# A change to a kernel

A Trainium2 kernel in raw Bass. Each change is traced through the code before it is run; then its result is given, and at the end why.

## The inputs

From the reference program:

~~~python
kernel_name = 'mk_gnn_preln_d2_gnn_r8_b4b69a'
~~~

The reference program's inputs, by name, type and shape:

~~~text
x: float32 [12500, 128]
src: int32 [200000]
dst: int32 [200000]
edge_type_460: int32 [200000]
L0_gnn_Wn_w: float32 [128, 128]
L0_gnn_Wn_b: float32 [128]
L0_gnn_Wg_w: float32 [128, 128]
L0_gnn_Wg_b: float32 [128]
L0_gnn_Wa_w: float32 [128, 128]
L0_gnn_Wa_b: float32 [128]
L1_gnn_emb_rel: float32 [460, 128]
L1_gnn_attn_fc_w: float32 [128, 384]
L1_gnn_attn_fc2_w: float32 [1, 128]
L1_gnn_loop_weight: float32 [128, 128]
~~~

## The kernel

This version passes the check below. Parts that the changes do not touch are left out, as marked.

~~~python
from contextlib import ExitStack
import concourse.bass as bass
from concourse import mybir
F32 = mybir.dt.float32
BF16 = mybir.dt.bfloat16
I32 = mybir.dt.int32
ALU = mybir.AluOpType
ACT = mybir.ActivationFunctionType
AX = mybir.AxisListType.X
P = 128
NODES, D = 12500, 128
EDGES = 200000
# ... lines 13 to 17 left out
BLOCKS = -(-(CHUNKS + TILES) // P)
ROWS = BLOCKS * P
ITEMS = ROWS
W = 4
# ... lines 22 to 33 left out
SRC_HI, SRC_LO, LANES = 13, 8, 8
G = 7
# ... lines 36 to 42 left out
STACK = 3 * HIGHS
PACK = 16384
S = 16
QUAD = 4
# ... lines 47 to 50 left out
def wait(eng, sem, value):
    if isinstance(value, int) and value <= 0:
        return
    eng.wait_ge(sem, value)
# ... lines 55 to 58 left out
class Core:
# ... lines 60 to 69 left out
    def sem(self, name):
        if self.cleared is not None:
            self.cleared.append(self.nc.alloc_semaphore(name=name))
            return self.cleared[-1]
        return self.ctx.enter_context(self.nc.semaphore(name))
# ... lines 75 to 80 left out
def bc(ap, shape):
    return ap.to_broadcast(shape)
def stage_constants(nc, k):
    with ExitStack() as ctx:
        c = Core(nc, ctx)
        zeroed, made = c.sem("c_zeroed"), c.sem("c_made")
# ... lines 87 to 102 left out
        def _(dve):
            dve.memset(k.ones[:], 1.0)
# ... lines 105 to 110 left out
def stage_load(nc, k, src, dst, typ):
    with ExitStack() as ctx:
# ... lines 113 to 120 left out
        ready, loaded, flat_in, fallen, counted = (
            c.sem("l_" + s) for s in ("ready", "loaded", "flat_in", "fallen", "counted"))
# ... lines 123 to 127 left out
        def _(sp):
            sp.dma_start(flat[:], dst.rearrange("(p j) -> p j", j=run)).then_inc(flat_in, 16)
            sp.wait_ge(ready, 4)
# ... lines 131 to 142 left out
        def _(dve):
            for n, pad in enumerate((PAD_NODE, PAD_NODE, 0)):
                dve.memset(k.raw[:, n, full, :], pad).then_inc(ready, 1)
            dve.memset(follower[:], NODES_P).then_inc(ready, 1)
# ... lines 147 to 156 left out
        def _(pe):
            pe.wait_ge(fallen, 4)
            pe.matmul(total[:, 0:1], k.ones[:], fell[:], start=True, stop=True).then_inc(counted, 1)
def stage_sort(nc, k):
    with ExitStack() as ctx:
# ... lines 162 to 179 left out
        for turn in range(2):
            with ExitStack() as inner:
                q = Core(nc, inner, clears=True)
                (rows_made, turned, taken, digits, hots, counted, link, ranked, placed, landed, loaded, read,
                 turns) = (q.sem(f"r{turn}_" + s) for s in (
                     "rows_made", "turned", "taken", "digits", "hots", "counted", "link", "ranked", "placed", "landed",
# ... lines 186 to 188 left out
                def _(dve):
# ... lines 190 to 193 left out
                    dve.wait_ge(taken, 3 * BLOCKS)
                    dve.tensor_scalar(digit_i[:], record[:, :, 1], 7 if turn else P - 1, None,
                                      ALU.arith_shift_right if turn else ALU.bitwise_and).then_inc(digits, 1)
# ... lines 197 to 231 left out
                def _(pe):
                    pe.wait_ge(rows_made, 1)
                    for m in range(3 * BLOCKS):
                        n, b = divmod(m, BLOCKS)
                        if m >= 2:
                            pe.wait_ge(taken, m - 1)
# ... lines 238 to 251 left out
                def _(act):
                    for m in range(3 * BLOCKS):
                        n, b = divmod(m, BLOCKS)
                        act.wait_ge(turned, m + 1)
                        act.copy(record[:, b * P:(b + 1) * P, n], psT[:, m % 2, 0:P]).then_inc(taken, 1)
# ... lines 257 to 272 left out
def stage_edges(nc, k, x):
    with ExitStack() as ctx:
# ... lines 275 to 279 left out
        turn = spare_rows[:, 3 * ROWS:6 * ROWS].rearrange("p (n b f) -> p n b f", n=3, b=BLOCKS)
# ... lines 281 to 300 left out
        x_in = [c.sem("e_x_in0"), c.sem("e_x_in1")]
        rated, cleared, tail_in, varied, rooted = (c.sem("e_" + n) for n in ("rated", "cleared", "tail_in", "varied", "rooted"))
# ... lines 303 to 306 left out
        link, packs, dsts, stored, counts, totalled, tiled, chunked, numbered, gathered = (
            c.sem("e_" + n) for n in ("link", "packs", "dsts", "stored", "counts", "totalled", "tiled", "chunked",
                                      "numbered", "gathered"))
        highs, locals_, lows, srcs, turns, done, copied, kept, tiles_out, tiles_in = (
            c.sem("e_" + n) for n in ("highs", "locals", "lows", "srcs", "turns", "done", "copied", "kept", "tiles_out",
# ... lines 312 to 340 left out
        def _(dve):
# ... lines 342 to 351 left out
            link_up(dve.tensor_tensor(below[:], bc(first_tile[:].unsqueeze(1), [P, TILES, BLOCKS]),
                                      bc(k.iota[:, 0:TILES].unsqueeze(2), [P, TILES, BLOCKS]), ALU.is_le))
# ... lines 354 to 359 left out
            link_up(dve.tensor_tensor(below2[:], bc(last[:].unsqueeze(1), [P, BLOCKS, TILES]),
                                      bc(item_no[:].unsqueeze(2), [P, BLOCKS, TILES]), ALU.is_le))
# ... lines 362 to 390 left out
            link_up(dve.tensor_tensor(turn[:, 2], item[:, 1], bc(tile_node[:].unsqueeze(2), [P, BLOCKS, P]),
# ... lines 392 to 394 left out
            dve.tensor_copy(highb[:, 1], turn[:, 2]).then_inc(locals_, 1)
            link_up(dve.tensor_scalar(digit[:, 1], packed[:], PACK - 1, None, ALU.bitwise_and))
            link_up(dve.tensor_copy(item[:, 0], digit[:, 1]))
            link_up(dve.tensor_scalar(mask[:], turn[:, 2], 0.0, None, ALU.is_ge))
            link_up(dve.scalar_tensor_tensor(mask[:], turn[:, 2], float(P), mask[:], ALU.is_lt, ALU.mult))
            wide = bc(spare[:].unsqueeze(1), [P, BLOCKS, P])
            link_up(dve.tensor_tensor(item[:, 0], item[:, 0], wide, ALU.subtract))
            link_up(dve.tensor_tensor(item[:, 0], item[:, 0], mask[:], ALU.mult))
            dve.tensor_tensor(turn[:, 1], item[:, 0], wide, ALU.add).then_inc(srcs, 1)
            link_up(dve.tensor_scalar(packed[:], packed[:], 14, None, ALU.arith_shift_right))
            link_up(dve.tensor_scalar(packed[:], packed[:], LOWS - 1, None, ALU.bitwise_and))
            dve.tensor_copy(turn[:, 0], packed[:]).then_inc(lows, 1)
# ... lines 407 to 410 left out
        def _(pe):
            pe.wait_ge(counts, 1)
            pe.matmul(totals[:, 0:TILES], k.ones[:], count[:], start=True, stop=True).then_inc(totalled, 1)
# ... lines 414 to 416 left out
            for q, (f, b0) in enumerate(quads):
# ... lines 418 to 423 left out
                for b in range(b0, min(b0 + 4, BLOCKS)):
                    mm = pe.transpose(turned[:, q % 6, b - b0, :], turn[:, f, b, :], k.ident[:])
                mm.then_inc(turns, 1)
        @block.scalar
        def _(act):
            act.wait_ge(k.zeroed, 1)
            act.dma_start(k.table_d[SPOTS:SPOTS + PG * ALIGN, :].rearrange("(q p j) d -> p q (j d)", p=P, j=2),
                          bc(k.zero[:].unsqueeze(1), [P, PG, 2 * WIDE])).then_inc(k.emptied, 16)
# ... lines 432 to 446 left out
            act.copy(tile_rows[:], totals[0:BLOCKS, P:2 * P]).then_inc(copied, 1)
# ... lines 448 to 451 left out
            for q, (f, b0) in enumerate(quads):
# ... lines 453 to 455 left out
                act.copy(place[:, b0 * P:(b0 + m) * P], turned[:, q % 6, 0:m, :]).then_inc(done, 1)
def stage_buckets(nc, k, w):
    with ExitStack() as ctx:
# ... lines 459 to 463 left out
        M = SRC_HI * LANES
# ... lines 465 to 494 left out
        link, hots, counted, summed, turned, copied, numbered, wts, bias_in, biased = (
            c.sem("b_" + n) for n in ("link", "hots", "counted", "summed", "turned", "copied", "numbered", "wts", "bias_in",
# ... lines 497 to 504 left out
        def _(dve):
# ... lines 506 to 525 left out
            link_up(dve.scalar_tensor_tensor(k.skip.rearrange("p (c b) -> p c b", b=BANKED),
                                             k.cols[:, 1].rearrange("p (c b) -> p c b", b=BANKED), float(NODES_P),
                                             bc(lane_row[:].unsqueeze(1), [P, ITEMS // BANKED, BANKED]), ALU.is_ge, ALU.mult))
# ... lines 529 to 536 left out
            dve.tensor_tensor(k.biases[:, 1], k.biases[:, 1], k.biases[:, 2], ALU.add).then_inc(biased, 1)
            dve.wait_ge(counted, 1)
            found = ps[0:M, 0:PARTS * SRC_LO * LANES].rearrange("p (v c) -> p v c", c=LANES)
            link_up(dve.tensor_tensor(lanes[0:M], found, bc(same_lane[0:M].unsqueeze(1), [M, PARTS * SRC_LO, LANES]), ALU.mult))
            link_up(dve.tensor_reduce(lane_sum[0:M], lanes[0:M], AX, ALU.add))
            for n in range(PARTS):
                link_up(dve.tensor_tensor(spread[0:M, n], bc(lane_sum[0:M, n * SRC_LO:(n + 1) * SRC_LO].unsqueeze(1), [M, SRC_HI, SRC_LO]),
                                          bc(same_hi[0:M].unsqueeze(2), [M, SRC_HI, SRC_LO]), ALU.mult))
# ... lines 545 to 556 left out
            for n in range(PARTS):
                link_up(dve.tensor_tensor(passed[:], bc(upto[:, n].unsqueeze(1), [P, PB, TILES]),
                                          bc(pair_no[:].unsqueeze(2), [P, PB, TILES]), ALU.is_le))
# ... lines 560 to 570 left out
        def _(pe):
            pe.wait_ge(hots, SRC_HI + SRC_LO)
            for j in range(CALLS):
                at = slice(j * LANES, (j + 1) * LANES)
                n, at_part = divmod(j, CALLS // PARTS)
                mm = pe.matmul(ps[0:M, n * SRC_LO * LANES:(n + 1) * SRC_LO * LANES], hi_hot[:, j].rearrange("p h c -> p (h c)"),
                               lo_hot[:, :, at], start=(at_part == 0), stop=(at_part == CALLS // PARTS - 1))
            mm.then_inc(counted, 1)
            pe.wait_ge(link, marks["spread"])
            pe.matmul(ps_total[:, 0:PARTS * SRC_HI * SRC_LO], k.ones[0:M], spread[0:M].rearrange("p r h v -> p (r h v)"),
                      start=True, stop=True).then_inc(summed, 1)
            pe.wait_ge(link, marks["tile"])
            pe.transpose(ps_tile[0:2 * PARTS * PB, 0:P], pair_rows[:].rearrange("p a r b -> p (a r b)"), k.ident[:]).then_inc(turned, 1)
        @block.scalar
        def _(act):
            act.wait_ge(turned, 1)
            act.copy(k.pair_lines, ps_tile[0:2 * PARTS * PB, 0:P]).then_inc(copied, 1)
        @block.sync
        def _(sp):
            for n, name in enumerate(("L0_gnn_Wa_w", "L0_gnn_Wn_w")):
                sp.dma_start(k.mix[:, n, :], w[name]).then_inc(wts, 16)
            for n, name in enumerate(("L0_gnn_Wa_b", "L0_gnn_Wn_b", "L0_gnn_Wg_b")):
                sp.dma_start(k.biases[:, n, :], w[name].partition_broadcast(P)).then_inc(bias_in, 16)
            sp.wait_ge(wts, 32)
def stage_messages0(nc, k, x):
    with ExitStack() as ctx:
        c = Core(nc, ctx)
        RING = 4
        wide = c.sb("m_wide", [P, RING, W * P], BF16)
        member = c.sb("m_member", [P, 2, W, P])
        BOTH = TILES + LOWS
        hot = c.sb("m_hot", [P, 2, W, BOTH], BF16)
        chosen = c.sb("m_chosen", [P, W, BOTH])
        spot = c.sb("m_spot", [P, W])
        place = c.sb("m_place", [P, RING, W], I32)
        rows = c.sb("m_rows", [P, RING, W, WIDE])
        high = c.sb("m_high", [STACK, RING, W * P], BF16)
        pick = c.sb("m_pick", [STACK, 2, W * P], BF16)
        back = c.sb("m_back", [P, RING, PG, 2 * WIDE])
        match = c.sb("m_match", [P, 2, 2 * PG, P])
        ps_rows = c.ps("m_ps_rows", [P, 2, W, D])
        ps_both = c.ps("m_ps_both", [P, 2, 512])
        both = ps_both[:, :, 0:W * BOTH].rearrange("p s (w t) -> p s w t", w=W)
        ps_count = c.ps("m_ps_count", [P, 512])
        ps_sum = c.ps("m_ps_sum", [P, 2, 512])
        ps_flip = c.ps("m_ps_flip", [P, FOUR, P])
        ps_mix = ps_sum[:].rearrange("p s (t n d) -> p (s t) n d", t=2, n=2)
        spare = k.rows[:].rearrange("p t d -> p (t d)")
        def fours(at, n):
            return spare[:, at * FOUR * D:(at + n) * FOUR * D].rearrange("p (s t d) -> p s t d", s=n, t=FOUR)
        xq, hidden, hiddenT, gate, pre = (fours(*a) for a in ((0, 4), (4, 4), (8, 2), (10, 2), (12, 4)))
# ... lines 622 to 629 stand in the diff
        chunks = back[:].rearrange("p r q (j d) -> p r (q j) d", j=2)
        wide_in = [c.sem(f"m_wide_in{r}") for r in range(RING)]
        members, hots, picks, ranked, read, spots, places, types, masked, summed, rowed, counted = (
            c.sem("m_" + s) for s in ("members", "hots", "picks", "ranked", "read", "spots", "places", "types", "masked",
                                      "summed", "rowed", "counted"))
        based = c.sem("m_based")
        landed = [c.sem(f"m_landed{r}") for r in range(RING)]
        turns = c.sem("m_turns")
        back_in = [c.sem(f"m_back_in{r}") for r in range(RING)]
        filled, distances, matches, extras, totals, added, emptied = (
            c.sem("m_" + s) for s in ("filled", "distances", "matches", "extras", "totals", "added", "emptied"))
        block = ctx.enter_context(nc.Block())
        GS = ITEMS // W
        STEPS = GS // RING
        PER = STEPS // PARTS
        assert STEPS * W * RING == ITEMS and PER * PARTS == STEPS
        LAG = PER + 1
        SUMS = STEPS
        LATE = STEPS - LAG
        MINE = 3
        x_rows = x[0:FULL4 * FOUR * P, :].rearrange("(g t p) d -> g p t d", p=P, t=FOUR)
        pre_rows = k.pre_d[0:FULL4 * FOUR * P, :].rearrange("(g t p) d -> g p t d", p=P, t=FOUR)
        pre_last = k.pre_d[FULL4 * FOUR * P:, :].rearrange("(t p) d -> p t d", p=P)
        dsts = k.item_dst_d.rearrange("(g t) e -> g (t e)", t=W)
        highs = k.item_high_d.rearrange("(g t) e -> g (t e)", t=W)
        def items(g):
            return bass.ds(g * W, W)
        def pairs(h):
            return bass.ds(h * PG, PG)
        tile_of = k.pair_row[0:1, 0].rearrange("a r p -> a (r p)")
        row_of = k.pair_row[0:1, 1].rearrange("a r (g q) -> a (r g) q", q=PG)
        LEAD = 4
        UP = FOURS - FULL4
        assert W == FOUR and TILES - FULL4 * FOUR == 2 and FOURS < RING * PER
        def some(q):
            return FOUR if not isinstance(q, int) or q < FULL4 else TILES - FULL4 * FOUR
        def there(q):
            return not isinstance(q, int) or 0 <= q < FOURS
        def nodes_of(q):
            return bass.ds(q * FOUR, some(q))
        def in_front(slot):
            for g in range(-LEAD, 0):
# ... lines 672 to 675 left out
        def _(sp):
            sp.wait_ge(k.emptied, 16)
            for end in load_numbers(nc, mybir.EngineType.SP, k.end_at[:], SPOTS - 2 * ALIGN):
                sp.dma_start(k.table_d[bass.ds(end, 2 * ALIGN), :].rearrange("(q p j) d -> p q (j d)", p=P, j=2),
                             bc(k.zero[:].unsqueeze(1), [P, 2, 2 * WIDE])).then_inc(ended, 16)
# ... lines 681 to 698 left out
            def keep(g, r, i):
                q = g
                if there(q):
                    sp.wait_ge(pres, q + 1)
                    t = some(q)
                    view = pre_rows if t == FOUR else pre_last
                    sp.dma_start(group(view, q) if t == FOUR else view, pre[:, r, 0:t]).then_inc(pre_out[r], 16)
            def zeros():
                sp.wait_ge(ended, 16 * PARTS)
                for a in range(POOLED, TILES, 14):
                    for end in load_numbers(nc, mybir.EngineType.SP, k.fill_at[0:1, a:a + 14], SPOTS - ALIGN):
                        sp.dma_start(k.table_d[bass.ds(end, ALIGN), :].rearrange("(p j) d -> p (j d)", j=2),
                                     k.zero[:]).then_inc(begun, 16)
# ... lines 712 to 738 left out
            sp.dma_start(k.pair_d.rearrange("(b p) -> b p", p=P), k.pair_lines).then_inc(rows_out, 16)
            sp.wait_ge(rows_out, 16)
            for n in range(2):
                sp.dma_start(k.pair_row[:, n], k.pair_d.rearrange("(a n r p) -> a n r p", a=1, n=2, r=PARTS)[:, n, :, 0:PAIRS]
                             ).then_inc(rows_in, 16)
            run(ENDED, CLEARS, 0, True, False)
            run(CLEARS, PER, 0, False, False)
            sp.wait_ge(rows_in, 32)
# ... lines 747 to 764 left out
        @block.vector
        def _(dve):
            def matrices(g, r, i):
                s = r % 2
                wait(dve, summed, g - 1)
                dve.wait_ge(wide_in[r], 32 * (i + 1))
                dve.tensor_scalar(member[:, s].rearrange("p w e -> p (w e)"), wide[:, r], k.iota_p[:, 0:1], None,
                                  ALU.is_equal).then_inc(members, 1)
                dve.tensor_tensor(hot[:, s, :, 0:TILES], bc(k.iota[:, 0:TILES].unsqueeze(1), [P, W, TILES]),
                                  bc(k.src_tile[:, items(g)].unsqueeze(2), [P, W, TILES]), ALU.is_equal).then_inc(hots, 1)
                dve.tensor_tensor(hot[:, s, :, TILES:], bc(k.iota[:, 0:LOWS].unsqueeze(1), [P, W, LOWS]),
                                  bc(k.cols[:, 0, items(g)].unsqueeze(2), [P, W, LOWS]), ALU.is_equal).then_inc(hots, 1)
                wait(dve, ranked, g - 1)
                dve.tensor_scalar(pick[:, s], high[:, r], k.type_row[:, 0:1], None, ALU.is_equal).then_inc(picks, 1)
            def results(g, r, i):
                s = r % 2
                dve.wait_ge(ranked, g + 1)
                wait(dve, types, g)
                dve.wait_ge(hots, 2 * g + 2)
                dve.tensor_tensor(chosen[:], hot[:, s], both[:, s], ALU.mult).then_inc(read, 1)
                dve.wait_ge(read, g + 1)
                dve.tensor_reduce(spot[:], chosen[:, :, 0:TILES], AX, ALU.add).then_inc(spots, 1)
                dve.tensor_reduce(k.z_type[:, items(g)], chosen[:, :, TILES:], AX, ALU.add).then_inc(types, 1)
                dve.wait_ge(spots, g + 1)
                wait(dve, landed[r], 16 * W * i)
                dve.tensor_tensor(place[:, r], spot[:], k.skip[:, items(g)], ALU.add).then_inc(places, 1)
            def move_on(g, s, n):
                dve.wait_ge(counted, g + 1)
                wait(dve, ranked, g)
                dve.tensor_tensor(k.base[:, 1 - s], k.base[:, s], ps_count[:, 0:TILES], ALU.add).then_inc(based, 1)
            def begin(n):
                wait(dve, based, RING * PER * n + n)
                dve.tensor_copy(k.base[:, 0], k.begin[:, n]).then_inc(based, 1)
            def choose(i, r):
                h = RING * i + r
                dve.wait_ge(back_in[r], 16 * (i + 1))
                wait(dve, totals, PG * (h - 1))
                dve.tensor_tensor(match[:, r % 2, 0:MINE], bc(chunks[:, r, 0:MINE, D].unsqueeze(2), [P, MINE, P]),
                                  bc(k.iota[:].unsqueeze(1), [P, MINE, P]), ALU.is_equal).then_inc(extras, 1)
            def add(h, s):
                tiles = load_numbers(nc, mybir.EngineType.DVE, tile_of[:, pairs(h)], TILES - 1)
                dve.wait_ge(totals, PG * (h + 1))
                for q in range(PG):
# ... lines 808 to 823 stand in the diff
                    dve.wait_ge(opened, q + 1)
# ... lines 825 to 831 stand in the diff
                    matrices(g, r, i)
                    if makes:
                        slot(g, r, i)
                    h = RING * (i - LAG) + r
                    if sums:
                        choose(i - LAG, r)
                    if sums and not (isinstance(h, int) and h < 2):
                        add(h - 2, r % 2)
                    if not (isinstance(g, int) and g == 0):
                        results(g - 1, (r - 1) % RING, i if r else i - 1)
                    move_on(g, r % 2, n)
            dve.memset(x_last, 0.0).then_inc(blank, 1)
            begin(0)
            in_front(slot)
            step(0, 0, False, True)
            with dve.Fori(1, MADE + 1) as i:
                step(i, 0, False, True)
            for i in range(MADE + 1, ENDED):
                step(i, 0, False, True)
            with dve.Fori(ENDED, PER) as i:
                step(i, 0, False)
            for r in range(RING):
                dve.wait_ge(pre_out[r], 16 * len(range(r, FOURS, RING)))
            dve.wait_ge(ready, FOURS)
            dve.wait_ge(rows_out, 16)
            dve.memset(k.rows[:], 0.0).then_inc(emptied, 1)
            dve.wait_ge(emptied, 1)
            dve.wait_ge(rows_in, 32)
            for n in range(1, PARTS):
                begin(n)
                step(PER * n, n, n >= 2)
                if n == 1:
                    step(PER * n + 1, n, True)
                with dve.Fori(PER * n + 1 + (n == 1), PER * (n + 1)) as i:
                    step(i, n, True)
            results(GS - 1, RING - 1, STEPS - 1)
            dve.wait_ge(types, GS)
            dve.wait_ge(places, GS)
            dve.tensor_scalar(k.skip, k.skip, 1.0, LOW, ALU.min, ALU.mult).then_inc(masked, 1)
            dve.wait_ge(masked, 1)
            dve.tensor_tensor(k.z_type[:], k.skip, k.z_type[:], ALU.add).then_inc(masked, 1)
            with dve.Fori(LATE, SUMS) as i:
                for r in range(RING):
# ... lines 875 to 877 left out
            add(RING * SUMS - 1, 1)
        @block.tensor
        def _(pe):
            def count(g, s, n):
                pe.wait_ge(hots, 2 * g + 1)
                pe.wait_ge(based, g + n + 1)
                for t in range(W):
                    mm = pe.matmul(ps_count[:, 0:TILES], k.allb[:], hot[:, s, t, 0:TILES], start=(t == 0), stop=(t == W - 1))
                mm.then_inc(counted, 1)
            def before(g, s):
                rank = both[:, s, :, 0:TILES]
                pe.matmul(rank, k.ident[:], bc(k.base[:, s].unsqueeze(1), [P, W, TILES]), start=True, stop=False)
                for t in range(W - 1):
                    pe.matmul(rank[:, t + 1:W], k.allb[:], bc(hot[:, s, t, 0:TILES].unsqueeze(1), [P, W - 1 - t, TILES]),
                              start=False, stop=False)
                for t in range(W):
                    mm = pe.matmul(rank[:, t], k.upper[:], hot[:, s, t, 0:TILES], start=False, stop=(t == W - 1))
                mm.then_inc(ranked, 1)
            def product(g, s, makes):
                tiles = load_numbers(nc, mybir.EngineType.PE, k.tile_row[0:1, items(g)], TILES - 1)
                pe.wait_ge(members, g + 1)
                if makes:
                    pe.wait_ge(ready, min(g + 1, FOURS) if isinstance(g, int) else g + 1)
                wait(pe, rowed, g - 1)
                for t in range(W):
                    mm = pe.matmul(ps_rows[:, s, t, :], member[:, s, t, :],
                                   k.u[:, bass.ds(tiles[t], 1), :].squeeze(1), start=True, stop=True)
                mm.then_inc(summed, 1)
            def kinds(g, s):
                pe.wait_ge(picks, g + 1)
                wait(pe, read, g - 1)
                for t in range(W):
                    pe.matmul(both[:, s, t, TILES:], pick[:, s, t * P:(t + 1) * P], k.type_table[:], start=True, stop=True)
            def sum_up(h, r):
                pe.wait_ge(matches, h + 1)
                pe.wait_ge(extras, h + 1)
                wait(pe, added, PG * (h - 1))
                for q in range(PG):
                    for j in range(2):
                        mm = pe.matmul(total[:, r % 2, q], match[:, r % 2, 2 * q + j], chunks[:, r, 2 * q + j, 0:D],
                                       start=(j == 0), stop=(j == 1))
                    mm.then_inc(totals, 1)
            def mix(q, r):
# ... lines 921 to 928 stand in the diff
                    pe.wait_ge(scaled, q + 1)
                    wait(pe, taken, q)
                    for t in range(some(q)):
                        mm = pe.transpose(ps_flip[:, t, :], hidden[:, r, t, :], k.ident[:])
                    mm.then_inc(flipped, 1)
            def slot(g, r, i):
                mix(g + 2, (r + 2) % RING)
                flip(g + 3, (r + 3) % RING)
            def step(i, n, sums, makes=False):
                for r in range(RING):
                    g = RING * i + r
                    if makes:
                        slot(g, r, i)
                    count(g, r % 2, n)
                    product(g, r % 2, makes)
                    kinds(g, r % 2)
                    before(g, r % 2)
                    h = RING * (i - LAG) + r
                    if sums and not (isinstance(h, int) and h == 0):
                        sum_up(h - 1, (r - 1) % RING)
            in_front(slot)
            step(0, 0, False, True)
            with pe.Fori(1, MADE + 1) as i:
                step(i, 0, False, True)
            for i in range(MADE + 1, ENDED):
                step(i, 0, False, True)
            with pe.Fori(ENDED, PER) as i:
                step(i, 0, False)
            pe.wait_ge(pres, FOURS)
            for n in range(1, PARTS):
                step(PER * n, n, n >= 2)
                if n == 1:
                    step(PER * n + 1, n, True)
                with pe.Fori(PER * n + 1 + (n == 1), PER * (n + 1)) as i:
                    step(i, n, True)
            with pe.Fori(LATE, SUMS) as i:
                for r in range(RING):
                    sum_up(RING * i + r - 1, (r - 1) % RING)
            sum_up(RING * SUMS - 1, RING - 1)
        @block.scalar
        def _(act):
            def send(i, r):
                g = RING * i + r
                wait(act, landed[r], 16 * W * i)
                act.wait_ge(summed, g + 1)
                act.copy(rows[:, r, :, 0:D], ps_rows[:, r % 2])
                act.copy(rows[:, r, :, D], k.src_low[:, items(g)]).then_inc(rowed, 1)
            def choose(i, r, a):
                h = RING * i + r
                act.wait_ge(back_in[r], 16 * (i + 1))
                wait(act, totals, PG * (h - 1))
                for n in range(a, 2 * PG):
                    op = act.activation(match[:, r % 2, n], k.iota[:], ACT.Abs, scale=-1.0, bias=chunks[:, r, n, D:D + 1])
                op.then_inc(distances, 1)
                act.wait_ge(distances, h + 1)
                act.activation(match[:, r % 2, a:2 * PG], match[:, r % 2, a:2 * PG], ACT.Relu, scale=-1.0,
                               bias=k.ones[:, 0:1]).then_inc(matches, 1)
            def fetch_x(q, r):
                if there(q) and some(q) == FOUR:
                    wait(act, scaled, q - RING + 1)
                    act.dma_start(xq[:, r], group(x_rows, q)).then_inc(x_in[r], 16)
            def scale(q, r, turn):
                if there(q):
                    full = some(q) == FOUR
                    act.wait_ge(x_in[r] if full else last_in, 16 * (turn + 1) if full else 32)
                    wait(act, ready, q - RING + 1)
                    for t in range(some(q)):
                        at = bass.ds(q * FOUR + t, 1)
                        op = act.activation(hidden[:, r, t], xq[:, r, t] if full else x_last[:, t], ACT.Relu,
                                            scale=k.rate[:, 0, at], bias=k.rate[:, 1, at])
                    op.then_inc(scaled, 1)
            def take(q, r):
                if there(q):
# ... lines 1002 to 1017 stand in the diff
                    if makes:
                        slot(RING * i + r, r, i, True)
                    else:
                        send(i, r)
                    if sums:
                        choose(i - LAG, r, MINE)
            for q in range(RING):
                fetch_x(q, q)
            act.wait_ge(blank, 1)
            at = FULL4 * FOUR * P
            act.dma_start(x_last[:, 0], x[at:at + P, :]).then_inc(last_in, 16)
            act.dma_start(x_last[0:NODES - at - P, 1], x[at + P:NODES, :]).then_inc(last_in, 16)
            in_front(slot)
            step(0, False, True)
            with act.Fori(1, MADE + 1) as i:
                step(i, False, True)
            for i in range(MADE + 1, ENDED):
                step(i, False, True)
            with act.Fori(ENDED, PER) as i:
                step(i, False)
            for n in range(1, PARTS):
                step(PER * n, n >= 2)
                if n == 1:
                    step(PER * n + 1, True)
                with act.Fori(PER * n + 1 + (n == 1), PER * (n + 1)) as i:
                    step(i, True)
            with act.Fori(LATE, SUMS) as i:
                for r in range(RING):
                    choose(i, r, MINE)
        @block.gpsimd
        def _(pool):
            def step(i):
                for r in range(RING):
                    g = RING * i + r
                    pool.wait_ge(places, g + 1)
                    pool.wait_ge(rowed, g + 1)
                    pool.sem_inc(turns, 1)
                    for t in range(W):
                        pool.indirect_dma_start(k.table_d[:], bass.IndirectOffsetOnAxis(place[:, r, t:t + 1], 0),
                                                rows[:, r, t, :], None).then_inc(landed[r], 16)
            pool.wait_ge(ended, 16 * PARTS)
            for a in range(0, POOLED, 14):
                for end in load_numbers(nc, mybir.EngineType.Pool, k.fill_at[0:1, a:a + 14], SPOTS - ALIGN):
                    pool.dma_start(k.table_d[bass.ds(end, ALIGN), :].rearrange("(p j) d -> p (j d)", j=2), k.zero[:]
                                   ).then_inc(poured, 16)
            pool.wait_ge(poured, 16 * POOLED)
            pool.wait_ge(begun, 16 * (TILES - POOLED))
# ... lines 1065 to 1071 left out
def stage_weights1(nc, k, w):
    with ExitStack() as ctx:
# ... lines 1074 to 1086 left out
        loaded, prods, taken, zeroed = (c.sem("w_" + s) for s in ("loaded", "prods", "taken", "zeroed"))
# ... lines 1088 to 1099 left out
        def _(dve):
            dve.memset(emb[:, RELS // P, :], 0.0).then_inc(zeroed, 1)
            dve.wait_ge(prods, 1)
            dve.tensor_copy(vec[:], psv[:, 0:3]).then_inc(taken, 1)
            dve.wait_ge(loaded, 16 * 6)
            dve.tensor_copy(k.w1[:, D:D + 2], psv[:, 0:2]).then_inc(taken, 1)
            dve.wait_ge(prods, 2)
            by_low = pse[:].rearrange("p t c -> p (t c)")[:, 0:HIGHS * LOWS].rearrange("p (h l) -> p l h", l=LOWS)
            for part in range(3):
                dve.tensor_copy(embT[:, :, part, :], by_low).then_inc(taken, 1)
            dve.tensor_scalar(third[:, 1:2], k.iota_p[0:STACK], float(HIGHS), None, ALU.is_ge).then_inc(taken, 1)
            dve.tensor_scalar(third[:, 2:3], k.iota_p[0:STACK], float(2 * HIGHS), None, ALU.is_ge).then_inc(taken, 1)
            dve.wait_ge(taken, 7)
            dve.tensor_tensor(third[:, 0:1], third[:, 1:2], third[:, 2:3], ALU.add).then_inc(taken, 1)
            dve.tensor_tensor(third[:, 1:2], third[:, 1:2], third[:, 2:3], ALU.subtract).then_inc(taken, 1)
            dve.wait_ge(taken, 9)
            dve.scalar_tensor_tensor(k.type_row[:], third[:, 0:1], -float(HIGHS), k.iota_p[0:STACK], ALU.mult, ALU.add).then_inc(taken, 1)
            dve.wait_ge(taken, 10)
            dve.tensor_scalar(third[:, 0:1], third[:, 0:1], 0.0, None, ALU.is_equal).then_inc(taken, 1)
            dve.wait_ge(prods, 3)
            dve.tensor_copy(rel[:], psr[0:STACK, 0:LOWS]).then_inc(taken, 1)
            dve.wait_ge(taken, 12)
            split3(dve, taken, 12, rel_parts[:], rel_left[:], rel[:])
            dve.wait_ge(taken, 17)
            dve.tensor_scalar(k.type_table[:], rel_parts[:, 0, :], third[:, 0:1], None, ALU.mult).then_inc(taken, 1)
            for part in range(1, 3):
                dve.wait_ge(taken, 17 + part)
                dve.scalar_tensor_tensor(k.type_table[:], rel_parts[:, part, :], third[:, part:part + 1], k.type_table[:],
                                         ALU.mult, ALU.add).then_inc(taken, 1)
        @block.tensor
        def _(pe):
            pe.wait_ge(loaded, 16 * 6)
            for n in range(3):
                mm = pe.matmul(psv[:, n:n + 1], fc[:, n, :], fc2[:], start=True, stop=True)
            mm.then_inc(prods, 1)
            for t in range(RELTILES):
                mm = pe.transpose(pse[:, t, :], emb[:, t, :], k.ident[:])
            mm.then_inc(prods, 1)
            pe.wait_ge(taken, 5)
            for low in range(LOWS):
                mm = pe.matmul(psr[0:STACK, low:low + 1], embT[:, low].rearrange("p a h -> p (a h)"), vec[:, 2:3],
                               start=True, stop=True)
            mm.then_inc(prods, 1)
# ... lines 1143 to 1152 left out
def stage_nodes1(nc, k, x):
    with ExitStack() as ctx:
        c = Core(nc, ctx)
        xg = c.sb("p_x", [P, 2, G, D])
        pre = c.sb("p_pre", [P, 2, G, D])
# ... lines 1158 to 1166 left out
        x_in = [c.sem("p_x_in0"), c.sem("p_x_in1")]
        turned, copied, mult, prepared, gates, x1s, link, centred, squared, varied = (
            c.sem("p_" + s) for s in ("turned", "copied", "mult", "prepared", "gates", "x1s", "link", "centred",
                                      "squared", "varied"))
        noted, rooted, hs, turned2, copied2, looped, basics, taken = (
            c.sem("p_" + s) for s in ("noted", "rooted", "hs", "turned2", "copied2", "looped", "basics", "taken"))
        h_out = [c.sem("p_h_out0"), c.sem("p_h_out1")]
        b_out = [c.sem("p_b_out0"), c.sem("p_b_out1")]
# ... lines 1175 to 1178 left out
        tail_in = c.sem("p_tail_in")
        xv, prev, hv, bv = view(x[0:at_last, :]), view(k.pre_d), view(k.h1_d), view(k.basis_d)
        score_out = c.sem("p_score_out")
# ... lines 1182 to 1186 left out
        def wide(ap):
            return bc(ap.unsqueeze(2), [P, G, D])
# ... lines 1189 to 1198 left out
        def _(sp):
            def rows(g, s):
                wait(sp, x1s, g - 1)
                sp.dma_start(pre[:, s], group(prev, g)).then_inc(x_in[s], 16)
# ... lines 1203 to 1210 left out
            sp.dma_start(pre[:, 1], prev[GROUPS - 1]).then_inc(x_in[1], 16)
# ... lines 1212 to 1214 left out
        def _(dve):
            def prepare(g, s, i):
# ... lines 1217 to 1219 left out
                dve.tensor_tensor(act_in[:, s], psG[:, s, 0:G], pre[:, s], ALU.add).then_inc(prepared, 1)
# ... lines 1221 to 1246 left out
            def finish(g, s, i):
# ... lines 1248 to 1258 left out
                mv.then_inc(taken, 1)
# ... lines 1260 to 1271 left out
        def _(pe):
            def turn(g, s, i):
                wait(pe, copied, g)
                for t in range(G):
                    mm = pe.transpose(psT[:, t, :], k.rows[:, g * G + t, :], k.ident[:])
                mm.then_inc(turned, 1)
            def product(g, s, i):
                pe.wait_ge(copied, g + 1)
                wait(pe, prepared, g - 1)
                for t in range(G):
                    mm = pe.matmul(psG[:, s, t, :], aT[:, s, t, :], k.wg[:], start=True, stop=True)
                mm.then_inc(mult, 1)
            for g in range(GROUPS):
                turn(g, g % 2, g // 2)
# ... lines 1286 to 1288 left out
            def turn2(g, s, i):
                pe.wait_ge(hs, g + 1)
                wait(pe, copied2, g)
                for t in range(G):
                    mm = pe.transpose(psT[:, t, :], h[:, s, t, :], k.ident[:])
                mm.then_inc(turned2, 1)
            def product2(g, s, i):
                pe.wait_ge(copied2, g + 1)
                wait(pe, taken, g)
                for t in range(G):
                    at = (t % 3) * (D + 2)
                    mm = pe.matmul(psL[:, t // 3, at:at + D + 2], aT[:, s, t, :], k.w1[:], start=True, stop=True)
                mm.then_inc(looped, 1)
            in_pairs(pe, turn2, product2)
        @block.scalar
        def _(act):
            def copy(g, s, i):
                act.wait_ge(turned, g + 1)
                wait(act, mult, g - 1)
                act.copy(aT[:, s], psT[:, 0:G]).then_inc(copied, 1)
            def gate(g, s, i):
# ... lines 1310 to 1317 left out
            in_pairs(act, copy, gate)
# ... lines 1319 to 1321 left out
            def copy2(g, s, i):
# ... lines 1323 to 1326 left out
                act.copy(aT[:, s], psT[:, 0:G]).then_inc(copied2, 1)
            def store(g, s, i):
                act.wait_ge(basics, G * g + G)
                act.dma_start(group(bv, g), basis[:, s]).then_inc(b_out[s], 16)
                act.wait_ge(taken, g + 1)
                with nc.allow_non_contiguous_dma("a number beside each row"):
                    act.dma_start(group(hv, g)[:, :, D:D + 1], k.node_scores[:, 0, bass.ds(g * G, G)].unsqueeze(2)
# ... lines 1334 to 1339 left out
def stage_attention(nc, k):
    with ExitStack() as ctx:
        c = Core(nc, ctx, clears=True)
        RING, SLOTS, BANKS = 4, 8, 4
# ... lines 1344 to 1383 left out
        ones, emptied, tiles_in, hot, turned0, copied0, spread0, link = (
            c.sem("g_" + n) for n in ("ones", "emptied", "tiles_in", "hot", "turned0", "copied0", "spread0", "link"))
        wide_in = [c.sem("g_wide_in0"), c.sem("g_wide_in1")]
        row_in = [c.sem(f"g_row_in{r}") for r in range(RING)]
        places, minds, others, parted, turned, tabled, spread, topped, ran, owned = (
            c.sem("g_" + n) for n in ("places", "minds", "others", "parted", "turned", "tabled", "spread", "topped", "ran",
                                      "owned"))
        expanded, dropped, shrunk, weighed, weights, negated, distances, members, summed, added = (
            c.sem("g_" + n) for n in ("expanded", "dropped", "shrunk", "weighed", "weights", "negated", "distances",
                                      "members", "summed", "added"))
        turns = c.sem("g_turns")
# ... lines 1395 to 1414 left out
        def _(pool):
            pool.memset(rows[:, :, :, 0:1], 1.0).then_inc(ones, 1)
# ... lines 1417 to 1425 left out
        def _(dve):
            n = [0]
            def ready(op):
# ... lines 1429 to 1431 left out
            ready(dve.tensor_scalar(pick_at[:, 0], k.iota[0:3 * S, 0:S], 3.0, k.iota_p[0:3 * S, 0:1], ALU.mult, ALU.subtract))
            ready(dve.tensor_scalar(pick_at[:, 1], pick_at[:, 0], 0.0, None, ALU.is_le))
            ready(dve.tensor_scalar(pick_at[:, 2], pick_at[:, 0], -3.0, None, ALU.is_gt))
            ready(dve.tensor_tensor(pick_at[:, 0], pick_at[:, 1], pick_at[:, 2], ALU.mult))
            ready(dve.tensor_copy(pick[:], bc(pick_at[:, 0].unsqueeze(2), [3 * S, S, P])))
            ready(dve.memset(peak[:], 0.0))
            ready(dve.memset(low[:], LOW))
            dve.wait_ge(tiles_in, 16)
            ready(dve.tensor_copy(tile_b[:], tile_i[:]))
            dve.tensor_scalar(tile_hot[:], tile_b[0:TILES], k.iota_p[0:TILES, 0:1], None, ALU.is_equal).then_inc(hot, 1)
            ready(dve.tensor_tensor(gap[:, 1:], tile_b[:, 1:], tile_b[:, 0:ITEMS - 1], ALU.not_equal))
            ready(dve.memset(gap[:, 0:1], 1.0))
            ready(dve.tensor_scalar(gap[:], gap[:], LOW, None, ALU.mult))
            dve.memset(k.acc[:], 0.0).then_inc(emptied, 1)
            for a in range(0, ITEMS, 512):
                m = min(512, ITEMS - a)
                dve.wait_ge(spread0, a // 512 + 1)
                ready(dve.tensor_copy(own[:, a:a + m], ps[:, a // 512, 0:m]))
            ready(dve.tensor_copy(own_parts[:, :, 0], own[:]))
            ready(dve.tensor_tensor(tile_b[:], own[:], own_parts[:, :, 0], ALU.subtract))
            ready(dve.tensor_copy(own_parts[:, :, 1], tile_b[:]))
# ... lines 1453 to 1493 left out
            def weighs(g, r, i):
# ... lines 1495 to 1498 left out
                chain(g, 14, dve.tensor_tensor(score[:], edge[:, s, :, 0:2], bc(edge[:, s, :, 2:3], [P, S, 2]), ALU.add))
# ... lines 1500 to 1534 left out
        def _(pe):
# ... lines 1536 to 1541 left out
            pe.wait_ge(ones, 1)
            pe.wait_ge(owned, 1)
            def turn(g, r, i):
# ... lines 1545 to 1548 left out
            def values(g, r, i, q):
# ... lines 1550 to 1554 left out
                for t in range(QUAD):
                    mm = pe.matmul(ps_v[:, q % 2, t * P:(t + 1) * P], pick[:, QUAD * q + t], table[:, s],
                                   start=False, stop=(t == QUAD - 1))
                mm.then_inc(spread, 1)
            def expand(g, r, i):
# ... lines 1560 to 1563 left out
                for j in range(S):
                    mm = pe.matmul(ps_e[:, 6 * j:6 * (j + 1)], mine[:, s, j * P:(j + 1) * P], run_parts[:, s, j],
                                   start=True, stop=True)
                mm.then_inc(expanded, 1)
# ... lines 1568 to 1575 left out
            def one(g, r, i):
                then = not (isinstance(g, int) and g == 0)
                turn(g, r, i)
# ... lines 1579 to 1591 left out
        def _(act):
            act.wait_ge(turned0, 1)
            act.copy(scores_t[:], ps_t[0:TILES, 0:P]).then_inc(copied0, 1)
            def put(g, r):
                if not (isinstance(g, int) and g < RING):
                    act.wait_ge(summed, S * (g - RING + 1))
                act.copy(place[:, r], k.place_col[:, items(g)]).then_inc(places, 1)
# ... lines 1599 to 1605 left out
            def keep(g, r, i):
# ... lines 1607 to 1609 left out
                act.copy(table[:, s], ps_t[0:3 * S, 0:P]).then_inc(tabled, 1)
# ... lines 1611 to 1613 left out
                act.copy(run_parts[:, s, :, 3:6], own_parts[:, items(g), :]).then_inc(owned, 1)
# ... lines 1615 to 1652 left out
def stage_out(nc, k, out):
    with ExitStack() as ctx:
# ... lines 1655 to 1659 left out
        b_in = [c.sem("o_b_in0"), c.sem("o_b_in1")]
        r_out = [c.sem("o_r_out0"), c.sem("o_r_out1")]
        dens, means, sums = (c.sem("o_" + s) for s in ("dens", "means", "sums"))
# ... lines 1663 to 1675 left out
        def _(dve):
# ... lines 1677 to 1680 left out
            for g in range(GROUPS):
# ... lines 1682 to 1684 left out
                dve.tensor_tensor(mean[:], k.acc[:, g * G:(g + 1) * G, 1:D + 1],
                                  bc(den[:, 1, g * G:(g + 1) * G].unsqueeze(2), [P, G, D]), ALU.mult).then_inc(means, 1)
# ... lines 1687 to 1703 left out
def build(nc, x, src, dst, typ, w, out):
# ... lines 1705 to 1715 left out
    with ExitStack() as ctx:
# ... lines 1717 to 1720 left out
        k.ones = c.sb("ones", [P, P])
        k.identb = c.sb("identb", [P, P], BF16)
        k.zero = c.sb("zero", [P, 2 * WIDE])
        k.zeroed, k.emptied = (c.sem(n) for n in ("zeroed", "emptied"))
# ... lines 1725 to 1741 left out
        with ExitStack() as kept:
# ... lines 1743 to 1745 left out
            k.mix = spare[:, FREE + 2 * D:FREE + 4 * D].rearrange("p (n d) -> p n d", n=2)
            k.biases = spare[:, FREE + 4 * D:FREE + 7 * D].rearrange("p (n d) -> p n d", n=3)
# ... lines 1748 to 1788 left out
~~~

## The check

Each version is built for the chip and then run in the instruction-level simulator with its race detector on. The run must end, and the outputs must be finite and agree with the reference within bounds. A version can fail by a data race, a semaphore race, a deadlock, NaN or inf, wrong values, a read of memory that it has not written, or a refusal by the build. The simulator fills memory that was never written with NaN and refuses most reads of bytes that still belong to an earlier tile.

## Change 1, to the kernel above

~~~diff
--- before.py
+++ after.py
@@ -622,8 +622,8 @@
         x_last = spare[:, 16 * FOUR * D:16 * FOUR * D + 2 * D].rearrange("p (t d) -> p t d", t=2)
         x_in = [c.sem(f"m_x_in{r}") for r in range(4)]
         pre_out = [c.sem(f"m_pre_out{r}") for r in range(4)]
-        blank, last_in, scaled, flipped, taken, mixed, leaned, pres, opened, ready, begun, poured, ended, rows_out, rows_in = (
-            c.sem("m_" + n) for n in ("blank", "last_in", "scaled", "flipped", "taken", "mixed", "leaned", "pres", "opened",
+        blank, last_in, scaled, flipped, taken, mixed, pres, opened, ready, begun, poured, ended, rows_out, rows_in = (
+            c.sem("m_" + n) for n in ("blank", "last_in", "scaled", "flipped", "taken", "mixed", "pres", "opened",
                                       "ready", "begun", "poured", "ended", "rows_out", "rows_in"))
         POOLED = 42
         total = ps_sum[:, :, 0:PG * D].rearrange("p s (q d) -> p s q d", q=PG)
@@ -808,16 +808,6 @@
                     wait(dve, added, PG * h + q)
                     mine = k.rows[:, bass.ds(tiles[q], 1), :].squeeze(1)
                     dve.tensor_tensor(mine, mine, total[:, s, q], ALU.add).then_inc(added, 1)
-            def lean(q, r, turn):
-                if there(q):
-                    s, t = r % 2, some(q)
-                    dve.wait_ge(mixed, q + 1)
-                    wait(dve, ready, q - 1)
-                    dve.tensor_tensor(gate[:, s, 0:t], ps_mix[:, 0:t, 0, :], bc(k.biases[:, 0].unsqueeze(1), [P, t, D]),
-                                      ALU.add).then_inc(leaned, 1)
-                    wait(dve, pre_out[r], 16 * turn)
-                    dve.tensor_tensor(pre[:, r, 0:t], ps_mix[:, 0:t, 1, :], bc(k.biases[:, 1].unsqueeze(1), [P, t, D]),
-                                      ALU.add).then_inc(pres, 1)
             def weigh(q, r):
                 if there(q):
                     t = some(q)
@@ -825,7 +815,6 @@
                     dve.tensor_tensor(k.u[:, nodes_of(q), :], hidden[:, r, 0:t], gate[:, r % 2, 0:t], ALU.mult).then_inc(ready, 1)
             def slot(g, r, i):
                 weigh(g + 1, (r + 1) % RING)
-                lean(g + 2, (r + 2) % RING, i + (r + 2) // RING)
             def step(i, n, sums, makes=False):
                 for r in range(RING):
                     g = RING * i + r
@@ -921,8 +910,10 @@
                 if there(q):
                     pe.wait_ge(taken, q + 1)
                     wait(pe, pres, q)
+                    wait(pe, opened, q)
                     for t in range(some(q)):
-                        mm = pe.matmul(ps_mix[:, t], hiddenT[:, r % 2, t, :], k.mix[:], start=True, stop=True)
+                        pe.matmul(ps_mix[:, t], hiddenT[:, r % 2, t, :], k.mix[:], start=True, stop=False)
+                        mm = pe.matmul(ps_mix[:, t], k.ones[0:1, :], k.biases[0:1, 0:2], start=False, stop=True)
                     mm.then_inc(mixed, 1)
             def flip(q, r):
                 if there(q):
@@ -1002,16 +993,19 @@
                     act.wait_ge(flipped, q + 1)
                     wait(act, mixed, q - 1)
                     act.copy(hiddenT[:, r % 2, 0:some(q)], ps_flip[:, 0:some(q)]).then_inc(taken, 1)
-            def opens(q, r):
+            def opens(q, r, turn):
                 if there(q):
-                    act.wait_ge(leaned, q + 1)
-                    act.activation(gate[:, r % 2, 0:some(q)], gate[:, r % 2, 0:some(q)], ACT.Sigmoid).then_inc(opened, 1)
+                    act.wait_ge(mixed, q + 1)
+                    wait(act, pre_out[r], 16 * turn)
+                    act.copy(pre[:, r, 0:some(q)], ps_mix[:, 0:some(q), 1, :]).then_inc(pres, 1)
+                    wait(act, ready, q - 1)
+                    act.activation(gate[:, r % 2, 0:some(q)], ps_mix[:, 0:some(q), 0, :], ACT.Sigmoid).then_inc(opened, 1)
             def slot(g, r, i, sends=False):
                 scale(g + 4, r, i + 1)
                 take(g + 3, (r + 3) % RING)
                 if sends:
                     send(i, r)
-                opens(g + 2, (r + 2) % RING)
+                opens(g + 2, (r + 2) % RING, i + (r + 2) // RING)
                 fetch_x(g + 8, r)
             def step(i, sums, makes=False):
                 for r in range(RING):
~~~

### Trace

1. The diff, in order.
- Names: semaphore `leaned` goes. `c.sem` is called once less.
- DVE: `lean` goes. It read `ps_mix` and `k.biases`, wrote `gate` and `pre`, and incremented `leaned` and `pres`.
- DVE `slot`: the call to `lean` goes, and `weigh` stays.
- PE `mix`: a wait on `opened` is added. Each `t` becomes two matmuls, the second with `k.ones[0:1, :]` and `k.biases[0:1, 0:2]`.
- ACT `opens`: it takes `turn`, waits on `mixed` and `pre_out[r]`, copies to `pre` (incrementing `pres`), waits on `ready`, and applies Sigmoid from PSUM to `gate` (incrementing `opened`).
- ACT `slot`: passes `i + (r + 2) // RING`.

2. Shapes of the added matmul. `ps_mix` is `ps_sum` viewed as four `[2, D]` pieces, so `ps_mix[:, t]` is 256 fp32 words, 1 KiB. Bank 0 holds t=0,1 and bank 1 holds t=2,3. The stationary operand is `[1, 128]`, the moving one `[1, 2, 128]`, both from partition 0 of SBUF, and the output is `[128, 2, 128]`. The contraction of 1 agrees on both sides. `k.ones` has the default type, as in the fp32 products elsewhere. Nothing crosses a bank.

3. Does the `start=True` of one `t` spoil another group? By the Trainium skill's PSUM page, a first matmul clears the written-bits of its whole bank while leaving data. PE issues t=0 start, t=0 add, t=1 start, t=1 add. The t=0 pair is finished before t=1 clears the bits, and t=1 writes only its own columns. The add to t=1 meets bits that t=1 has just set. No two groups are open at once, so both sums hold.

4. Is the value the same? Row 0 of `k.biases` was filled with `w[name].partition_broadcast(P)`, and `k.biases[:, 1]` then received `k.biases[:, 2]` on all partitions. One times row 0, summed over a single partition, gives each output row Wa_b in column group 0 and Wn_b+Wg_b in group 1. `lean` added exactly those to `ps_mix[:, :, 0]` and `[:, :, 1]`. Sigmoid then applies to the same sum, now read straight from PSUM.

5. Are the biases still there when PE reads them? They sit at `FREE + 4 * D` of the spare rows, beside `k.mix`, which PE was already reading. They are written in `stage_buckets`, an earlier block. `k.type_table` follows the same pattern: written by DVE in `stage_weights1`, read here by PE in `kinds` with no wait on DVE's `taken`. The destroyer is `dve.memset(k.rows[:], 0.0)`, after `dve.wait_ge(ready, FOURS)`. Ready 25 needs `weigh(24)`, which waits for opened 25. ACT waited for mixed 25 before that, and `mixed` is on the last matmul; matmuls complete in order. Every bias read precedes the memset.

6. `ps_mix` between trips. `mix(q)` overwrites both banks. Its readers on `q-1` are ACT's copy (`pres` reaches q) and ACT's Sigmoid (`opened` reaches q). For q=0 both waits are skipped; for q=7 both ask for 7; for q=24 both ask for 24. Each reader has its own completed increment, so neither a write nor a PE/ACT bank conflict overlaps. ACT reads only after `mixed` is q+1.

7. Then `ps_sum` becomes `total`. PE passes `pe.wait_ge(pres, FOURS)`, but `pres` no longer marks the last read: Sigmoid 24 comes after it. Could `sum_up(0)` write bank 0 during that Sigmoid? `sum_up` begins with `pe.wait_ge(extras, h + 1)`. Extras come from DVE `choose`, whose first call is after `dve.wait_ge(ready, FOURS)`. Ready 25 follows opened 25, which follows that Sigmoid. The indirect chain orders them even though the wait on `pres` is too early.

8. `gate` has two slots. `opens(q)` writes slot q%2, last read by `weigh(q-2)`, which makes `ready` q-1. The line `wait(act, ready, q - 1)` asks for exactly that: q=2 asks 1, q=7 asks 6, q=24 asks 23. The increment sits on the reading multiply. `weigh(q)` reads after opened q+1, which covers the write.

9. `pre` has four slots. `opens(g + 2, (r + 2) % RING, i + (r + 2) // RING)` gives turn = q//4. For g=2, r=2, i=0: q=4, slot 0, turn 1, so `pre_out[0]` must be 16, meaning the store of q=0 has landed. For q=24: slot 0, turn 6, 96. In front, g=-2 gives q=0; by the form `scale(g + 4, r, i + 1)`, i is -1 and the turn 0. The lines of `in_front` are partly omitted, but the call already supplied this i to `lean`. SP sends after pres q+1, on the copy itself.

10. Waits lost with `lean`: `mixed` q+1 before reading PSUM moves to ACT; `ready` q-1 and `pre_out` move too. Did DVE need its `mixed` wait for `hidden`? `weigh` reads `hidden` after opened q+1, which follows mixed, taken, flipped and scaled. ACT's rewrite still waits for ready q-3. No printed line names `leaned` any more.

11. Can the new waits close a cycle? At slot g, ACT runs `scale(g+4)`, `take(g+3)`, `send(g)`, `opens(g+2)`. `opens(g+2)` needs mixed g+3, from PE `mix(g+2)` at the head of its slot g; that needs taken g+3 (ACT slot g-1) and opened g+2 (ACT slot g-1). It also needs ready g+1, from DVE `weigh(g)` in slot g-1, which needs opened g+1 (ACT slot g-2). `send(g)` needs summed g+1: PE `product(g)` after `mix(g+2)` and `flip(g+3)`, wanting ready g+1 and scaled g+4, both from slot g-1.

12. At g=0: `opens(2)` needs ready 1 from `weigh(0)` in slot -1, needing opened 1 from ACT slot -2. At g=5: `opens(7)` needs ready 6 from DVE step 4, reached after `results(2)` and `matrices(4)`, whose summed wait is 3. At g=22: `opens(24)` needs ready 23 from step 21. All point backwards. DVE no longer waits for mixed g+3, which loosens it. SP's omitted loads are not visible, but `keep(g-2)` needs only pres g-1, from ACT slot g-4.

13. Semaphore ownership: `pres` and `opened` are incremented by ACT alone, `ready` by DVE alone, `mixed` by PE alone. Extra waiters do not add incrementers. ACT may read and write these memories, and `pre` and `gate` are in SBUF.

14. Weighing: no fault follows from the printed lines. The riskiest access is the last Sigmoid's read of `ps_sum` against the first `total` write, closed by `pe.wait_ge(extras, h + 1)` through DVE's `ready` wait. The K=1 matmul is legal and gives the old sum. The version is expected to pass.

Verdict before the run: it passes the check (chance of passing: 88 in 100).

### Result

The version passed the check. It also gave the right result on a Trainium2 chip.

## Why change 1 passed

A near version failed with a data race:

~~~text
PsumBankConflict: PSUM bank conflict (core 0): Activation READ(m_ps_sum) and the earlier DVE READ(m_ps_sum) both use PSUM bank 5, partitions 0-31, and nothing orders them: the earlier instruction is DVE instruction #259 and engine Activation is only synchronized with DVE instructions through #257.
Prior Instruction I-4095 : DVE TensorCopy wait:S[m_mixed]>=1 out=[dt.float32@sum_rows_set+6144:[[12544, 128], [1, 512]]] in=[dt.float32@m_ps_sum_set+128:[[1024, 128], [256, 4], [1, 128]]]  update:S[m_pres]++1
[cut]
~~~

From that version to this one:

~~~diff
--- before.py
+++ after.py
@@ -809,10 +809,4 @@
                     mine = k.rows[:, bass.ds(tiles[q], 1), :].squeeze(1)
                     dve.tensor_tensor(mine, mine, total[:, s, q], ALU.add).then_inc(added, 1)
-            def lean(q, r, turn):
-                if there(q):
-                    t = some(q)
-                    dve.wait_ge(mixed, q + 1)
-                    wait(dve, pre_out[r], 16 * turn)
-                    dve.tensor_copy(pre[:, r, 0:t], ps_mix[:, 0:t, 1, :]).then_inc(pres, 1)
             def weigh(q, r):
                 if there(q):
@@ -822,5 +816,4 @@
             def slot(g, r, i):
                 weigh(g + 1, (r + 1) % RING)
-                lean(g + 2, (r + 2) % RING, i + (r + 2) // RING)
             def step(i, n, sums, makes=False):
                 for r in range(RING):
@@ -1001,7 +994,9 @@
                     wait(act, mixed, q - 1)
                     act.copy(hiddenT[:, r % 2, 0:some(q)], ps_flip[:, 0:some(q)]).then_inc(taken, 1)
-            def opens(q, r):
+            def opens(q, r, turn):
                 if there(q):
                     act.wait_ge(mixed, q + 1)
+                    wait(act, pre_out[r], 16 * turn)
+                    act.copy(pre[:, r, 0:some(q)], ps_mix[:, 0:some(q), 1, :]).then_inc(pres, 1)
                     wait(act, ready, q - 1)
                     act.activation(gate[:, r % 2, 0:some(q)], ps_mix[:, 0:some(q), 0, :], ACT.Sigmoid).then_inc(opened, 1)
@@ -1011,5 +1006,5 @@
                 if sends:
                     send(i, r)
-                opens(g + 2, (r + 2) % RING)
+                opens(g + 2, (r + 2) % RING, i + (r + 2) // RING)
                 fetch_x(g + 8, r)
             def step(i, sums, makes=False):
~~~

The easiest place to break was the pair of reads of `ps_mix`. Its pieces `[:, :, 0, :]` and `[:, :, 1, :]` are different columns of the same banks, and both are ready once `mixed` reaches q+1. The deciding rule, from the Trainium skill's PSUM page and from the message, is that two engines must not access one bank and 32-partition quadrant at once. This holds for two reads and for disjoint columns.

In the near version DVE ran `dve.tensor_copy(pre[:, r, 0:t], ps_mix[:, 0:t, 1, :])` while ACT applied Sigmoid to piece 0. At q=0 both waited only on `mixed`, since their waits on `pre_out[r]` and `ready` are skipped there; for later q those waits concern earlier trips and do not order the two reads. The message names the DVE copy, I-4095 (`wait:S[m_mixed]>=1`, update `S[m_pres]`), which is `lean(0)`. The ACT reader is not shown; it is likely the Sigmoid of `opens(0)`. ACT was synchronized with DVE only through #257, and the copy is #259.

The passing line is `act.copy(pre[:, r, 0:some(q)], ps_mix[:, 0:some(q), 1, :]).then_inc(pres, 1)`: both readers now sit on ACT's FIFO queue. In the kernel before change 1, DVE did both reads and ACT's Sigmoid took `gate` from SBUF. PE's next overwrite waits for `pres` and `opened`, one per reader.

The trace in hindsight. The forecast was right. Step 6 decided it, by listing both readers of `ps_mix` as ACT's and matching each to a wait in `mix`; it spoke only of "a PE/ACT bank conflict" and never raised the clash of two readers on different engines, the fault of the near version.

Step 7 is false in "`sum_up` begins with `pe.wait_ge(extras, h + 1)`": the first line is `pe.wait_ge(matches, h + 1)`. That wait also closes the doubt from the ACT side, since ACT's `choose` follows the last Sigmoid in its queue. The `extras` chain stands.

Step 5 rests on left-out lines for where `k.biases` lies; steps 9 and 12 rest on left-out lines of `in_front` and of SP's calls. The result settles that the build takes the one-row bias matmul and that no deadlock arises.

To carry over. When a change makes engines read PSUM directly, list every reader of each bank and quadrant by engine: two engines reading disjoint columns after the same wait still conflict unless something orders them.
